# Cross-attention followed by a top-two mixture-of-experts feed-forward layer, with residuals

A Trainium2 kernel in raw Bass, and a series of changes to it. Each change is traced through the code, then its result is given.

The kernel runs five hand-written engine streams that meet only through semaphores. A list of work units (`xt`, `k`, `q`, `v`, `max`, `mt` and later kinds) passes through three PSUM banks of `WB`: PE fills a bank, DVE empties it, and `s_fill` and `s_free` count both in unit order. SP stacks high and low halves of keys and queries from `nat` into `KS` and `QS` and writes the softmax shift from `mrow` into a spare row, and ACT takes the Exp of the scores that PE weighs against `V`. Pool prepares constants, splits weights, adds the output bias, and finally gathers token rows and scatters expert results for the feed-forward tiles.

## The inputs

The reference program's inputs, by name, type and shape:

~~~text
x: float32 [4, 512, 256]
ctx_1024: float32 [4, 512, 256]
g_xattn: float32 [1]
g_ffn: float32 [1]
L0_xattn_Wq: float32 [16, 256, 16]
L0_xattn_bq: float32 [16, 16]
L0_xattn_Wk: float32 [16, 256, 16]
L0_xattn_bk: float32 [16, 16]
L0_xattn_Wv: float32 [16, 256, 16]
L0_xattn_bv: float32 [16, 16]
L0_xattn_Wo: float32 [256, 256]
L0_xattn_bo: float32 [256]
L0_ffn_gate_kernel: float32 [256, 8]
L0_ffn_w0_kernel: float32 [8, 256, 512]
L0_ffn_w1_kernel: float32 [8, 256, 512]
L0_ffn_wo_kernel: float32 [8, 512, 256]
~~~

## The kernel

This version passes the check below. Parts that the changes do not touch are left out, as marked.

~~~python
import concourse.bass as bass
from concourse import mybir
from contextlib import ExitStack
F32 = mybir.dt.float32
F16 = mybir.dt.float16
I32 = mybir.dt.int32
U32 = mybir.dt.uint32
ALU = mybir.AluOpType
ACT = mybir.ActivationFunctionType
AX_X = mybir.AxisListType.X
P = 128
EPS = 1e-5
WSCALE = 16.0
MSCALE = 256.0
def program(nc, x, ctxT, g_xattn, g_ffn, wq, bq, wk, bk, wv, bv, woT, bo, gate, w0, w1, wo, out):
    TOKENS, D = x.shape
    B, _, S = ctxT.shape
    KD = D // P
    TT = S // P
    TILES = TOKENS // P
    H = 16
    DH = D // H
    G = 4
    NG = H // G
    VW = DH + 1
    KS_ROWS = 3 * DH
    SLOTS = NG * TT
    _, NE = gate.shape
    HID = w0.shape[2]
    KH = HID // P
    REGION = TOKENS
    NT = (2 * TOKENS + NE * (P - 1)) // P
    SPARE = (NE - 1) * REGION + NT * P
    SCORE_SCALE = 1.0 / (float(DH) ** 0.5 * WSCALE * WSCALE)
    with ExitStack() as ctx:
        def sb(name, shape, dt):
            return ctx.enter_context(nc.sbuf_tensor(name, shape, dt))
        def psum(name, shape, dt=F32):
            return ctx.enter_context(nc.psum_tensor(name, shape, dt))
        def sem(name):
            return ctx.enter_context(nc.semaphore(name))
        ident = sb("ident", [P, P], F32)
        pad = sb("pad", [P, 1], F32)
        WE = sb("WE", [P, NE, 6, KD * HID], F16)
        last_expert = WE[:, NE - 1, :, :].rearrange("p a n -> p (a n)")
        X = sb("X", [P, TILES, D], F32)
# ... lines 47 to 67 left out
        QS = last_expert[:, 0:4096].rearrange("p (h s) -> p h s", h=H // 2)
        KS = sb("KS", [P, H // 2, 2, S], F16)
        V = sb("V", [P, 2, TT, H, VW], F32)
        mx = sb("mx", [P, 2, TT, G], F32)
        mrow = sb("mrow", [G, NG, S], F16)
        E = sb("E", [P, 4, 2, S], F32)
        OT = sb("OT", [P, 2, S], F32)
# ... lines 75 to 121 left out
        rows_d = nc.dram_tensor("rows_by_token", (TOKENS + P, D), F32, kind="Internal").ap()
        slot_d = nc.dram_tensor("entry_by_slot", (SPARE, 2), I32, kind="Internal").ap()
        SC = psum("SC", [P, 2, 2, S])
        PV = psum("PV", [P, S])
        NB = 3
        WB = psum("WB", [P, NB, 512])
        HB = SC
        TX, TM, YB = WB[:, 0, :], WB[:, 1, :], (WB[:, 2, :], PV)
# ... lines 130 to 188 left out
        NL = 4
# ... lines 190 to 201 left out
        s_add = sem("expert_output_added")
        slot_units = {s: [] for s in range(-1, B * SLOTS + 12)}
        def place(s, *unit):
            slot_units[s].append(unit)
        for b in range(B):
            base = SLOTS * (b - 1)
            at = (lambda o: -1) if b == 0 else (lambda o: base + o)
            for k in range(KD):
                place(at(0 + k), "xt", b, k)
            if b == 0:
                for c in range(2):
                    place(-1, "k", b, c)
            for c in range(2):
                if b:
                    place(at(2 + c), "k", b, c)
                place(at(2 + c), "q", b, c)
            for h in range(2):
                place(at(4 + h), "v", b, h)
        early = {(0, 0): (-1, -1), (0, 1): (0, 2), (0, 2): (2, 5), (0, 3): (5, 8)}
        for b in range(B):
            for g in range(NG):
                home = SLOTS * b + 4 * g
                first, last = early.get((b, g), (home - 10, home - 7))
# ... lines 225 to 240 left out
        def emptied(eng, *unit):
            eng.wait_ge(s_free, number[unit] + 1)
        def part_slot(n):
            return 3 * n + 1
        def context_slot(b):
            return SLOTS * (b - 2) + 7
        def since(i, first):
            return not isinstance(i, int) or i >= first
        def part_stage(n):
            return stage[:, 2 * (n % 2):2 * (n % 2) + 2, :, :].rearrange("p a k n -> p (a k n)")
        block = ctx.enter_context(nc.Block())
        @block.sync
        def _(sp):
# ... lines 254 to 259 left out
            for n, w in ((2, wv), (3, woT)):
                sp.dma_start(stage[:, n, :, :], w.rearrange("(k p) n -> p k n", p=P)).then_inc(s_w2, 16)
            sp.dma_start(X[:, TT:TILES, :], xr[:, TT:TILES, :]).then_inc(s_x, 16)
            for t, v in ((bv_b, bv), (bo_b, bo)):
                sp.dma_start(t[:, :], v.rearrange("(a n) -> a n", a=1).broadcast_to([P, D])).then_inc(s_small, 16)
            sp.dma_start(g32[:, :, :], gate.rearrange("(k p) n -> p k n", p=P)).then_inc(s_gate, 16)
            for n, v in enumerate((g_xattn, g_ffn)):
                sp.dma_start(gains[:, n:n + 1], v.rearrange("(a n) -> a n", a=1).broadcast_to([P, 1])).then_inc(s_small, 16)
            def stack(t, b, g):
                if b:
                    sp.wait_ge(s_score, 2 * (SLOTS * (b - 1) + TT * (g + 1)))
                elif g == 0:
                    sp.wait_ge(*(s_qpad, 2) if t == 0 else (s_kpad, 2))
                    sp.wait_ge(s_zpad, 2)
                if g == 0:
                    emptied(sp, "qk"[t], b, 1)
                for r in range(2):
                    i = 2 * g + r
                    for o, part in enumerate(((0, 0, 1), (0, 1, 0))[t]):
                        rows = slice(64 * r + DH * o, 64 * r + DH * (o + 1))
                        to = QS[rows, 2 * g:2 * g + 2, :] if t == 0 else KS[rows, 2 * g:2 * g + 2, r, :]
                        sp.dma_start(to, nat[DH * i:DH * i + DH, t, part, :, :]).then_inc(s_stack[g], 16)
            def stack_keys(b, g):
                stack(1, b, g)
            def stack_queries(b, g):
                stack(0, b, g)
            def maxima(b, g):
                emptied(sp, "mt", b, g)
                for r in range(2):
                    row = 64 * r + KS_ROWS
                    sp.dma_start(QS[row:row + 1, 2 * g:2 * g + 2, :],
                                 mrow[2 * r:2 * r + 2, g, :]).then_inc(s_mrow[g], 16)
            def store_rows(b, g):
                sp.wait_ge(s_xn2, b + 1)
                sp.dma_start(rows_d[0:TOKENS, :].rearrange("(t p) d -> p t d", p=P)[:, TT * b:TT * (b + 1), :],
                             xn[:, :, :]).then_inc(s_rows, 16)
            def clear(b, g):
                sp.wait_ge(s_empty, 1)
                sp.wait_ge(s_const, 1)
                sp.dma_start(slot_d.rearrange("(p n) a -> p n a", p=P), empty).then_inc(s_zero, 16)
                sp.dma_start(rows_d[TOKENS:TOKENS + P, :], nil).then_inc(s_zero, 16)
                sp.dma_start(out[TOKENS:TOKENS + P, :], nil).then_inc(s_zero, 16)
            def store_base(b, g):
                emptied(sp, "wo", b, 1)
                sp.dma_start(out[0:TOKENS, :].rearrange("(t p) d -> p t d", p=P)[:, TT * b:TT * (b + 1), :],
                             X[:, TT * b:TT * (b + 1), :]).then_inc(s_base, 16)
            jobs = [(-4.5, 3, clear, 0, 0)]
            for b in range(B):
                jobs.append((SLOTS * (b + 1) + 7, 2, store_rows, b, 0))
                jobs.append((SLOTS * (b + 1) + 8, 3, store_base, b, 0))
                for g in range(NG):
                    home = SLOTS * b + 4 * g
                    jobs.append((home - 12 if b else g - NG - 2, 0, stack_keys, b, g))
                    jobs.append((home - 12 if b else g - NG - 2, 0.5, stack_queries, b, g))
                    jobs.append((early.get((b, g), (0, home - 7))[1] if b or g else -3.5, 1, maxima, b, g))
            for _, _, job, b, g in sorted(jobs, key=lambda j: (j[0], j[1], j[3], j[4])):
                job(b, g)
            def load_entries(i, lane):
                at = sp.value_load(tile_s[0:1, bass.ds(i, 1)], min_val=0, max_val=SPARE - P)
                if since(i, NL):
                    sp.wait_ge(s_ids[lane], (i - lane) * (16 // NL))
                sp.dma_start(filled[:, bass.ds(i, 1), :], slot_d[bass.ds(at, P), :].rearrange(
                    "p (a c) -> p a c", a=1)).then_inc(s_ids[lane], 16)
            sp.wait_ge(s_idput, 16 * 2 * TILES)
            sp.wait_ge(s_tiles, 1)
            for i in range(NL):
# ... lines 326 to 335 left out
        def _(pool):
            steps = [0]
            def step(ins):
                steps[0] += 1
                ins.then_inc(s_pool, 1)
                pool.wait_ge(s_pool, steps[0])
            pool.dma_start(c32[:, :, :], ctxT[0].rearrange("(k p) s -> p k s", p=P)).then_inc(s_ctx, 16)
            nc.gpsimd.memset(pad[:, :], 0.0).then_inc(s_pad, 1)
            step(nc.gpsimd.memset(ident[:, :], 0.0))
            nc.gpsimd.affine_select(out=ident[:, :], in_=ident[:, :], compare_op=ALU.not_equal, fill=1.0,
                                    base=0, pattern=[[-1, P]], channel_multiplier=1).then_inc(s_ident, 1)
            pool.wait_ge(s_ident, 1)
            def pad_keys(r):
                nc.gpsimd.memset(KS[64 * r + 32:64 * r + 64, :, r, :], -MSCALE).then_inc(s_kpad, 1)
                pool.wait_ge(s_kpad, r + 1)
            def constants():
                step(nc.gpsimd.memset(ones[:, :], 1.0))
                step(nc.gpsimd.memset(earlier[:, :], 1.0))
                step(nc.gpsimd.affine_select(out=earlier[:, :], in_=earlier[:, :], compare_op=ALU.is_gt, fill=0.0,
                                             base=0, pattern=[[1, P]], channel_multiplier=-1))
                step(nc.gpsimd.iota(iota_e[:, :], pattern=[[1, NE]], base=0, channel_multiplier=0,
                                    allow_small_or_imprecise_dtypes=True))
                step(nc.gpsimd.iota(iota_t[:, :], pattern=[[1, NT]], base=0, channel_multiplier=0,
                                    allow_small_or_imprecise_dtypes=True))
                step(nc.gpsimd.iota(next_slot[:, :], pattern=[[REGION, NE]], base=0, channel_multiplier=0,
                                    allow_small_or_imprecise_dtypes=True))
                nc.gpsimd.iota(entry[:, :, :, 0], pattern=[[P, TILES], [0, 2]], base=0,
                               channel_multiplier=1).then_inc(s_const, 1)
            def load_part(n):
                e, m = divmod(n, 3)
                src = (w0, w1, wo)[m][e]
                pool.dma_start(part_stage(n).rearrange("p (k n) -> p k n", n=src.shape[1]),
                               src.rearrange("(k p) n -> p k n", p=P)).then_inc(s_we[n % 2], 16)
            def low_part(n):
                e, m = divmod(n, 3)
                if n == 0:
                    pool.wait_ge(s_wl, 3)
                    load_part(0)
                    load_part(1)
                pool.wait_ge(s_w16, n + 1)
                nc.gpsimd.tensor_tensor(WE[:, e, 2 * m + 1, :], part_stage(n), WE[:, e, 2 * m, :],
                                        ALU.subtract).then_inc(s_wsplit, 1)
                pool.wait_ge(s_wsplit, n + 1)
                load_part(n + 2)
            def low_context(b):
                pool.wait_ge(s_cth, b + 1)
                nc.gpsimd.tensor_tensor(ctl[:, :, :], c32[:, :, :], cth[:, :, :], ALU.subtract).then_inc(s_ctsplit, 1)
                if b + 1 < B:
                    pool.wait_ge(s_ctsplit, b + 1)
                    pool.dma_start(c32[:, :, :], ctxT[b + 1].rearrange("(k p) s -> p k s", p=P)).then_inc(s_ctx, 16)
            def output_bias(b):
                pool.wait_ge(s_xn, b + 1)
                if b == 0:
                    pool.wait_ge(s_bias, 1)
                rows = X[:, TT * b:TT * (b + 1), :]
                nc.gpsimd.tensor_tensor(rows, rows, bo_b[:, :].rearrange("p (a d) -> p a d", a=1).broadcast_to([P, TT, D]),
                                        ALU.add).then_inc(s_xbo, 1)
            def place_entries(b):
                pool.wait_ge(s_slot, b + 1)
                if b == 0:
                    pool.wait_ge(s_zero, 16 * 3)
                for t in range(TT * b, TT * (b + 1)):
                    for k in range(2):
                        pool.indirect_dma_start(slot_d[:, :], bass.IndirectOffsetOnAxis(slot[:, k, t:t + 1].bitcast(U32), 0),
                                                entry[:, t, k, :], None).then_inc(s_idput, 16)
            pad_keys(0)
            low_context(0)
            pad_keys(1)
            nc.gpsimd.memset(V[:, :, :, :, :], 1.0).then_inc(s_vone, 1)
            pool.wait_ge(s_vone, 1)
            step(nc.gpsimd.memset(nil, 0.0))
            step(nc.gpsimd.memset(empty, 0))
            nc.gpsimd.iota(slot_no, pattern=[[1, SPARE // P]], base=0, channel_multiplier=SPARE // P).then_inc(s_slotno, 1)
            constants()
            jobs = [(part_slot(n), 0, low_part, n) for n in range(3 * (NE - 1))]
            for b in range(B):
                if b:
                    jobs.append((context_slot(b), 1, low_context, b))
                jobs.append((SLOTS * (b - 1) + 3, 2, output_bias, b))
                if b < B - 1:
                    jobs.append((SLOTS * (b + 1) + 11, 3, place_entries, b))
            for _, _, job, arg in sorted(jobs, key=lambda j: j[0:2]):
                job(arg)
            pool.wait_ge(s_last_low, 1)
            load_part(3 * NE - 1)
            place_entries(B - 1)
            def gather(i):
                pool.wait_ge(s_ids[i % NL], 16 * (i // NL + 1))
                if i >= 2:
                    pool.wait_ge(s_tx, i - 1)
                pool.indirect_dma_start(xg[:, i % 2, :], None, rows_d[:, :], bass.IndirectOffsetOnAxis(
                    filled[:, i, 0:1].bitcast(U32), 0)).then_inc(s_xg[i % 2], 16)
            def scatter(i):
                pool.wait_ge(s_ysb, i + 1)
                if i:
                    pool.wait_ge(s_add, 16 * i)
                pool.indirect_dma_start(out[:, :], bass.IndirectOffsetOnAxis(filled[:, i, 0:1].bitcast(U32), 0),
                                        ysb[:, i % 2, :], None, compute_op=ALU.add).then_inc(s_add, 16)
            pool.wait_ge(s_rows, 16 * B)
            pool.wait_ge(s_base, 16 * B)
            pool.wait_ge(s_pv, B * SLOTS)
            LAG = 6
            for i in range(NT + LAG):
# ... lines 439 to 443 left out
        def _(act):
            def copy_output(act, q):
                act.wait_ge(s_pv, TT * (q + 1))
                if q >= 2:
                    emptied(act, "ot", (q - 2) // NG, (q - 2) % NG)
                nc.scalar.activation(OT[:, q % 2, :], PV[:, :], ACT.Copy).then_inc(s_ot, 1)
            def second_norm(b):
                act.wait_ge(s_stats2, b + 1)
                nc.scalar.activation(sd[:, TT * b:TT * (b + 1)], nw[:, 0, TT * b:TT * (b + 1)], ACT.Sqrt).then_inc(s_sqrt2, 1)
            def choice_exp(b):
                act.wait_ge(s_gap, b + 1)
                nc.scalar.activation(egap[:, :], gap[:, :], ACT.Exp).then_inc(s_egap, 1)
            def high_context(b):
                act.wait_ge(s_ctx, 16 * (b + 1))
                if b:
                    emptied(act, "v", b - 1, 1)
                nc.scalar.activation(cth[:, :, :], c32[:, :, :], ACT.Copy).then_inc(s_cth, 1)
            def high_part(n):
                e, m = divmod(n, 3)
                act.wait_ge(s_we[n % 2], 16 * (n // 2 + 1))
                nc.scalar.activation(WE[:, e, 2 * m, :], part_stage(n), ACT.Copy, scale=WSCALE).then_inc(s_whigh, 1)
                act.wait_ge(s_whigh, n + 1)
                nc.scalar.activation(part_stage(n), part_stage(n), ACT.Copy, scale=WSCALE).then_inc(s_w16, 1)
            def other_head_rows(r):
                if r == 0:
                    act.wait_ge(s_pad, 1)
                rows = slice(64 * (1 - r), 64 * (2 - r))
                nc.scalar.activation(KS[rows, :, r, :], pad[rows, 0:1].rearrange("p (a n) -> p a n", a=1).broadcast_to(
                    [64, H // 2, S]), ACT.Copy).then_inc(s_zpad, 1)
            other_head_rows(0)
            for n, t, loaded in ((0, 1, s_wk), (1, 0, s_wq)):
                act.wait_ge(loaded, 16)
                nc.scalar.activation(wh[:, t, :, :], stage[:, t, :, :], ACT.Copy, scale=WSCALE).then_inc(s_wh, 1)
                if n == 0:
                    high_context(0)
            for n, (lo, hi) in enumerate(((0, TT), (TT, TILES))):
                act.wait_ge(s_stats, hi // TT)
                nc.scalar.activation(sd[:, lo:hi], nw[:, 0, lo:hi], ACT.Sqrt).then_inc(s_sqrt, 1)
                if n == 0:
                    other_head_rows(1)
                    act.wait_ge(s_w2, 16 * 2)
                    nc.scalar.activation(wh[:, 2:4, :, :], stage[:, 2:4, :, :], ACT.Copy, scale=WSCALE).then_inc(s_wh, 1)
                    act.wait_ge(s_small, 16 * 4)
                    nc.scalar.activation(tg[:, :], gains[:, :], ACT.Tanh).then_inc(s_tanh, 1)
            high_context(1)
            act.wait_ge(s_zero, 16 * 3)
            parts = {part_slot(n): n for n in range(3 * (NE - 1))}
            contexts = {context_slot(b): b for b in range(2, B)}
            for n in range(2 * B * SLOTS):
                act.wait_ge(s_score, n + 1)
                if n >= 4:
                    act.wait_ge(s_pv, (n - 4) // 2 + 1)
                nc.scalar.activation(E[:, n % 4, :, :], SC[:, n % 2, :, :], ACT.Exp,
                                     scale=SCORE_SCALE).then_inc(s_exp, 1)
# ... lines 498 to 509 left out
            for n in range(3):
                act.wait_ge(s_we[(3 * NE - 3 + n) % 2], 16 * ((3 * NE - 3 + n) // 2 + 1))
                if n == 0:
                    emptied(act, "v", B - 1, 1)
# ... lines 514 to 517 left out
            def hidden(i, par):
                act.wait_ge(s_h, i + 1)
                if since(i, 2):
                    act.wait_ge(s_mid, i - 1)
                nc.scalar.activation(silu[:, par, :], HB[:, par, 0, :], ACT.Silu, scale=1.0 / WSCALE).then_inc(s_silu, 1)
            def output(i, par):
                act.wait_ge(s_y, i + 1)
                if since(i, 2):
                    act.wait_ge(s_add, i * 16 - 16)
                nc.scalar.activation(ysb[:, par, :], YB[par][:, 0:D], ACT.Copy,
                                     scale=filled[:, bass.ds(i, 1), 1].bitcast(F32)).then_inc(s_ysb, 1)
            def expert_step(i, par):
                if not (isinstance(i, int) and i >= NT):
                    hidden(i, par)
                if since(i, 2):
                    output(i - 2, par)
# ... lines 534 to 541 left out
        def _(dve):
            steps = [0]
            def step(ins):
                steps[0] += 1
                ins.then_inc(s_dve, 1)
                dve.wait_ge(s_dve, steps[0])
            def stats(lo, hi, ready):
                for t in range(lo, hi):
                    last = nc.vector.bn_stats(st6[:, t, :], X[:, t, :])
                step(last)
                for t in range(lo, hi):
                    last = nc.vector.bn_aggr(mv[:, t, :], st6[:, t, :])
                step(last)
                nc.vector.tensor_scalar(nw[:, 0, lo:hi], mv[:, lo:hi, 1], EPS, None, ALU.add).then_inc(ready, 1)
            def inverse_deviation(lo, hi, s_root, n):
                dve.wait_ge(s_root, n)
                v, a, r = nw[:, 0, lo:hi], nw[:, 1, lo:hi], rstd[:, lo:hi]
                step(nc.vector.reciprocal(r, sd[:, lo:hi]))
                step(nc.vector.tensor_tensor(a, r, r, ALU.mult))
                step(nc.vector.tensor_tensor(a, a, v, ALU.mult))
                step(nc.vector.tensor_scalar(a, a, -0.5, 1.5, ALU.mult, ALU.add))
                step(nc.vector.tensor_tensor(r, r, a, ALU.mult))
            def normalise(b, ready):
                if ready is s_xn2:
                    dve.wait_ge(s_fill, number["xt", min(b + 2, B - 1), 1] + 1)
                    stored = b
                else:
                    if b:
                        dve.wait_ge(s_fill, number["xt", b - 1, 1] + 1)
                    stored = b - 2
                if stored > 0:
                    dve.wait_ge(s_fill, number["xt2", stored - 1, 1] + 1)
                    dve.wait_ge(s_rows, 16 * stored)
                for t in range(TT):
                    n = TT * b + t
                    last = nc.vector.tensor_scalar(xn[:, t, :], X[:, n, :], mv[:, n, 0:1], rstd[:, n:n + 1],
                                                   ALU.subtract, ALU.mult)
                last.then_inc(ready, 1)
            def bank(n):
                return WB[:, n % NB, :]
            def split(high, low, src):
                step(nc.vector.tensor_copy(high, src))
                return nc.vector.tensor_tensor(low, src, high, ALU.subtract)
            def low_weights(which, n):
                dve.wait_ge(s_wh, n)
                nc.vector.scalar_tensor_tensor(out=wl[:, which, :, :].rearrange("p a k n -> p (a k n)"),
                                               in0=stage[:, which, :, :].rearrange("p a k n -> p (a k n)"), scalar=WSCALE,
                                               in1=wh[:, which, :, :].rearrange("p a k n -> p (a k n)"),
                                               op0=ALU.mult, op1=ALU.subtract).then_inc(s_wl, 1)
            def last_low(n):
                dve.wait_ge(s_last_high, n + 1)
                nc.vector.scalar_tensor_tensor(out=WE[:, NE - 1, 2 * n + 1, :], in0=part_stage(3 * NE - 3 + n),
                                               scalar=WSCALE, in1=WE[:, NE - 1, 2 * n, :],
                                               op0=ALU.mult, op1=ALU.subtract).then_inc(s_last_low, 1)
            def choose(b, src, n):
                if b:
# ... lines 598 to 617 left out
            def weigh_choices(b):
                dve.wait_ge(s_egap, b + 1)
                step(nc.vector.tensor_scalar(den[:, :], egap[:, :], 1.0, None, ALU.add))
                step(nc.vector.reciprocal(den[:, :], den[:, :]))
                step(nc.vector.tensor_scalar(weight[:, TT * b:TT * (b + 1), 0], den[:, :], tg[:, 1:2],
                                             1.0 / (WSCALE * WSCALE), ALU.mult, ALU.mult))
                nc.vector.tensor_tensor(weight[:, TT * b:TT * (b + 1), 1], weight[:, TT * b:TT * (b + 1), 0],
                                        egap[:, :], ALU.mult).then_inc(s_share, 1)
            def number_slots(b, src):
                ranks = src[:, 0:TT * NE].rearrange("p (t e) -> p t e", t=TT)
                step(nc.vector.tensor_tensor(slot_of[:, :, :], ranks, next_slot[:, :].rearrange(
                    "p (a e) -> p a e", a=1).broadcast_to([P, TT, NE]), ALU.add))
                for k in range(2):
                    step(nc.vector.tensor_tensor(chosen[:, :, :], slot_of[:, :, :],
                                                 pick[:, k, TT * b:TT * (b + 1), :], ALU.mult))
                    step(nc.vector.reduce_sum(slots_f[:, k, TT * b:TT * (b + 1)], chosen[:, :, :], AX_X))
                nc.vector.tensor_copy(slot[:, :, TT * b:TT * (b + 1)], slots_f[:, :, TT * b:TT * (b + 1)]).then_inc(s_slot, 1)
                dve.wait_ge(s_slot, b + 1)
                return nc.vector.tensor_tensor(next_slot[:, :], src[:, TT * NE:TT * NE + NE], next_slot[:, :], ALU.add)
            def list_tiles():
# ... lines 638 to 663 left out
                nc.vector.scalar_tensor_tensor(out=tile_s[:, :], in0=tile_f[:, 0, :], scalar=float(REGION),
                                               in1=tile_f[:, 2, :], op0=ALU.mult, op1=ALU.add).then_inc(s_tiles, 1)
            nc.vector.memset(PV[:, :], 0.0).then_inc(s_pz, 1)
            dve.wait_ge(s_x0, 16)
            stats(0, TT, s_stats)
            dve.wait_ge(s_qkbias, 16 * 2)
            step(nc.vector.tensor_scalar(bq_s[:, :, :], bq_s[:, :, :], WSCALE, None, ALU.mult))
            low_weights(slice(1, 2), 1)
            def pad_queries(r):
                nc.vector.memset(QS[64 * r + 32:64 * r + 64, :, :], 0.0).then_inc(s_qpad, 1)
            pad_queries(0)
            inverse_deviation(0, TT, s_sqrt, 1)
            normalise(0, s_xn)
            low_weights(slice(0, 1), 2)
            def empty_entries():
                dve.wait_ge(s_slotno, 1)
                nc.vector.tensor_scalar(empty[:, :, 0], slot_no, P - 1, TOKENS, ALU.bitwise_and,
                                        ALU.bitwise_or).then_inc(s_empty, 1)
            def other_preparations():
                dve.wait_ge(s_tanh, 1)
                step(nc.vector.tensor_scalar(tg16[:, :], tg[:, :], 1.0 / WSCALE, None, ALU.mult))
                nc.vector.tensor_scalar(bo_b[:, :], bo_b[:, :], tg[:, 0:1], None, ALU.mult).then_inc(s_bias, 1)
                dve.wait_ge(s_gate, 16)
                step(nc.vector.tensor_scalar(gh[:, :, :], g32[:, :, :], WSCALE, None, ALU.mult))
                nc.vector.scalar_tensor_tensor(out=gl[:, :, :].rearrange("p k n -> p (k n)"),
                                               in0=g32[:, :, :].rearrange("p k n -> p (k n)"), scalar=WSCALE,
                                               in1=gh[:, :, :].rearrange("p k n -> p (k n)"),
                                               op0=ALU.mult, op1=ALU.subtract).then_inc(s_gsplit, 1)
                dve.wait_ge(s_const, 1)
            for n, u in enumerate(order):
                kind, b = u[0], u[1]
                if n and order[n - 1] == ("mt", 0, 0):
                    other_preparations()
                    inverse_deviation(TT, TILES, s_sqrt, 2)
                if kind == "xt" and u[2] == 0 and b:
                    normalise(b, s_xn)
                if u == ("k", 0, 1):
                    pad_queries(1)
                if u == ("q", 0, 1):
                    empty_entries()
                if u == ("q", 0, 0):
                    low_weights(slice(2, 4), 3)
                if u == ("v", 0, 0):
                    dve.wait_ge(s_x, 16)
                early_stats = [("v", 0, 0), ("v", 0, 1), ("max", 0, 0, 0, 0)]
                if u in early_stats:
                    t = TT * (early_stats.index(u) + 1)
                    stats(t, t + TT, s_stats)
                if b == B - 1 and (kind, u[-1]) in (("at", 0), ("wo", 0), ("xt2", 0)):
                    last_low(("at", "wo", "xt2").index(kind))
                if kind == "xt2" and u[2] == 0:
                    inverse_deviation(TT * b, TT * (b + 1), s_sqrt2, b + 1)
                    normalise(b, s_xn2)
                dve.wait_ge(s_fill, n + 1)
                src = bank(n)
                if kind in ("xt", "at", "xt2") and n:
                    dve.wait_ge(s_free, n)
                if kind == "xt":
                    last = split(xth[:, u[2], :], xtl[:, u[2], :], src)
                elif kind in "qk":
                    t, c = "qk".index(kind), u[2]
                    if b and t == 1 and c == 0:
                        for g in range(NG):
                            dve.wait_ge(s_stack[g], 16 * 12 * b)
                    high, low = nat[:, t, 0, c, :], nat[:, t, 1, c, :]
                    step(nc.vector.tensor_scalar(high, src, bq_s[:, t, c:c + 1], None, ALU.add))
                    last = nc.vector.scalar_tensor_tensor(out=low, in0=src, scalar=bq_s[:, t, c:c + 1], in1=high,
                                                          op0=ALU.add, op1=ALU.subtract)
                elif kind == "v":
                    if b == 0:
                        dve.wait_ge(s_vone, 1)
                        dve.wait_ge(s_small, 16 * 4)
                    if b >= 2 and u[2] == 0:
                        dve.wait_ge(s_pv, SLOTS * (b - 1))
                    for tt in range(2):
                        last = nc.vector.scalar_tensor_tensor(
                            out=V[:, b % 2, 2 * u[2] + tt, :, 0:DH],
                            in0=src[:, D * tt:D * (tt + 1)].rearrange("p (h d) -> p h d", h=H), scalar=1.0 / WSCALE,
                            in1=bv_b[:, :].rearrange("p (h d) -> p h d", h=H), op0=ALU.mult, op1=ALU.add)
                elif kind == "max":
                    _, _, g, tt, j = u
                    last = nc.vector.reduce_max(mx[:, g % 2, tt, (j % 2) * 2 + j // 2:(j % 2) * 2 + j // 2 + 1],
                                                src, AX_X)
                elif kind == "mt":
                    g = u[2]
                    if b:
                        dve.wait_ge(s_mrow[g], 32 * b)
                    if b:
                        last = nc.vector.scalar_tensor_tensor(out=mrow[:, g, :], in0=WB[0:G, n % NB, :],
                                                              scalar=1.0 / MSCALE, in1=mrow[:, g, :],
                                                              op0=ALU.mult, op1=ALU.add)
                    else:
                        last = nc.vector.tensor_scalar(mrow[:, g, :], WB[0:G, n % NB, :], 1.0 / MSCALE, None, ALU.mult)
                elif kind == "ot":
                    g = u[2]
                    o = src.rearrange("p (t j w) -> p t j w", t=TT, j=G)
                    if b and g == 0:
                        dve.wait_ge(s_fill, number["at", b - 1, 1] + 1)
                    if b or g:
                        emptied(dve, "ot", b - (g == 0), (g - 1) % NG)
                    step(nc.vector.reciprocal(rec[:, :, :], o[:, :, :, DH]))
                    last = nc.vector.tensor_tensor(
# ... lines 766 to 788 left out
            def tile_split(i, par):
                dve.wait_ge(s_tx, i + 1)
                if since(i, 2):
                    dve.wait_ge(s_h, i - 1)
                nc.vector.tensor_copy(xs[:, par, 0, :], TX[:, 0:D]).then_inc(s_xhigh, 1)
                dve.wait_ge(s_xhigh, i + 1)
                nc.vector.tensor_tensor(xs[:, par, 1, :], TX[:, 0:D], xs[:, par, 0, :], ALU.subtract).then_inc(s_xs, 1)
            def middle(i, par):
                dve.wait_ge(s_silu, i + 1)
                if since(i, 2):
                    dve.wait_ge(s_tm, i - 1)
                nc.vector.tensor_tensor(mid[:, par, :], HB[:, par, 1, :], silu[:, par, :], ALU.mult).then_inc(s_mid, 1)
            def middle_split(i, par):
                dve.wait_ge(s_tm, i + 1)
                if since(i, 2):
                    dve.wait_ge(s_y, i - 1)
                nc.vector.tensor_copy(ms[:, par, 0, :], TM).then_inc(s_mhigh, 1)
                dve.wait_ge(s_mhigh, i + 1)
                nc.vector.tensor_tensor(ms[:, par, 1, :], TM, ms[:, par, 0, :], ALU.subtract).then_inc(s_ms, 1)
            def expert_step(i, par):
                if not (isinstance(i, int) and i >= NT - 1):
                    tile_split(i + 1, 1 - par)
                if since(i, 1):
                    middle_split(i - 1, 1 - par)
                if not (isinstance(i, int) and i >= NT):
                    middle(i, par)
# ... lines 815 to 823 left out
        def _(pe):
            count = [0]
            def three(dst, sh, sl, mh, ml, first, last):
                nc.tensor.matmul(dst, sh, mh, start=first, stop=False)
                nc.tensor.matmul(dst, sh, ml, start=False, stop=False)
                return nc.tensor.matmul(dst, sl, mh, start=False, stop=last)
            def unit(u):
# ... lines 831 to 834 left out
                if n >= NB:
                    pe.wait_ge(s_free, n - NB + 1)
                dst = WB[:, n % NB, :]
                if kind == "xt":
                    pe.wait_ge(s_xn, b + 1)
                    for t in range(TT):
                        last = nc.tensor.transpose(dst[:, P * t:P * (t + 1)], xn[:, t, P * u[2]:P * (u[2] + 1)], ident[:, :])
                elif kind in "qk":
                    t, c = "qk".index(kind), u[2]
                    if kind == "q":
                        emptied(pe, "xt", b, 1)
                    else:
                        pe.wait_ge(s_ctsplit, b + 1)
                    if b == 0:
                        pe.wait_ge(s_wl, 2 - t)
                    mh, ml = ((xth, xtl), (cth, ctl))[t]
                    for k in range(KD):
                        last = three(dst, wh[:, t, k, P * c:P * (c + 1)], wl[:, t, k, P * c:P * (c + 1)],
                                     mh[:, k, :], ml[:, k, :], k == 0, k == KD - 1)
                elif kind == "v":
                    if b == 0:
                        pe.wait_ge(s_wl, 3)
                    for tt in range(2):
                        tok = slice(P * (2 * u[2] + tt), P * (2 * u[2] + tt + 1))
# ... lines 859 to 910 left out
            def scores(n):
                s, pp = divmod(n, 2)
                b, s = divmod(s, SLOTS)
                g, st = divmod(s, TT)
                if (st, pp) == (0, 0):
                    pe.wait_ge(s_mrow[g], 32 * (b + 1))
                if n >= 2:
                    pe.wait_ge(s_exp, n - 1)
                for r in range(2):
                    last = nc.tensor.matmul(SC[:, n % 2, r, :], KS[:, 2 * g + pp, r, P * st:P * (st + 1)],
                                            QS[:, 2 * g + pp, :], start=True, stop=True)
                last.then_inc(s_score, 1)
            def weigh(s):
                b, q = divmod(s, SLOTS)
                g, st = divmod(q, TT)
                pe.wait_ge(s_exp, 2 * s + 2)
                if st == 0 and s:
                    pe.wait_ge(s_ot, s // TT)
                if st == 0 and g == 0:
                    emptied(pe, "v", b, 1)
                for j in range(G):
                    last = nc.tensor.matmul(PV[32 * j:32 * j + VW, :], V[:, b % 2, st, G * g + j, :],
                                            E[:, (2 * s + j // 2) % 4, j % 2, :], start=(st == 0), stop=(st == TT - 1))
                last.then_inc(s_pv, 1)
# ... lines 935 to 954 left out
            def turn_tile(i, par):
                pe.wait_ge(s_xg[par], i * 8 - 8 * par + 16)
                if since(i, 1):
                    pe.wait_ge(s_xs, i)
                for k in range(KD):
                    last = nc.tensor.transpose(TX[:, P * k:P * (k + 1)], xg[:, par, P * k:P * (k + 1)], ident[:, :])
                last.then_inc(s_tx, 1)
            def hidden(i, par, e):
                pe.wait_ge(s_xs, i + 1)
                if since(i, 2):
                    pe.wait_ge(s_mid, i - 1)
                for k in range(KD):
                    xh, xl = (xs[:, par, h, P * k:P * (k + 1)] for h in range(2))
                    for m in range(2):
                        high, low = (WE[:, bass.ds(e, 1), 2 * m + h, HID * k:HID * (k + 1)].rearrange(
                            "p a n -> p (a n)") for h in range(2))
                        last = three(HB[:, par, m, :], xh, xl, high, low, k == 0, k == KD - 1)
                last.then_inc(s_h, 1)
            def turn_middle(i, par):
                pe.wait_ge(s_mid, i + 1)
                if since(i, 1):
                    pe.wait_ge(s_ms, i)
                for k in range(KH):
                    last = nc.tensor.transpose(TM[:, P * k:P * (k + 1)], mid[:, par, P * k:P * (k + 1)], ident[:, :])
                last.then_inc(s_tm, 1)
            def output(i, par, e):
                pe.wait_ge(s_ms, i + 1)
                if since(i, 2):
                    pe.wait_ge(s_ysb, i - 1)
                for k in range(KH):
                    mh, ml = (ms[:, par, h, P * k:P * (k + 1)] for h in range(2))
                    high, low = (WE[:, bass.ds(e, 1), 4 + h, D * k:D * (k + 1)].rearrange(
                        "p a n -> p (a n)") for h in range(2))
                    last = three(YB[par][:, 0:D], mh, ml, high, low, k == 0, k == KH - 1)
                last.then_inc(s_y, 1)
            def expert(i):
                return pe.value_load(tile_e[0:1, bass.ds(i, 1)], min_val=0, max_val=NE - 1)
# ... lines 992 to 994 left out
            def expert_step(i, par):
                if not (isinstance(i, int) and i >= NT):
                    hidden(i, par, expert(i))
                if not (isinstance(i, int) and i >= NT - 1):
                    turn_tile(i + 1, 1 - par)
                if since(i, 1) and not (isinstance(i, int) and i > NT):
                    turn_middle(i - 1, 1 - par)
                if since(i, 2):
                    output(i - 2, par, expert(i - 2))
# ... lines 1004 to 1011 left out
_NAMES = ["x", "ctxT", "g_xattn", "g_ffn", "wq", "bq", "wk", "bk", "wv", "bv", "woT", "bo", "gate", "w0", "w1", "wo"]
def kernel(x, ctx_1024, g_xattn, g_ffn, L0_xattn_Wq, L0_xattn_bq, L0_xattn_Wk, L0_xattn_bk, L0_xattn_Wv, L0_xattn_bv,
# ... lines 1014 to 1018 left out
    def packed(a):
        return np.ascontiguousarray(np.asarray(a))
    B, S, D = x.shape
    H, _, DH = L0_xattn_Wq.shape
    heads = [2 * (2 * (i // 2) + c) + i % 2 for c in range(2) for i in range(H // 2)]
    def columns(w, order):
        return packed(np.asarray(w)[order].transpose(1, 0, 2).reshape(D, H * DH))
    arrays = {
# ... lines 1027 to 1039 left out
    aps = [nc.dram_tensor(f"in_{n}", arrays[n].shape, mb.dt.from_np(arrays[n].dtype), kind="ExternalInput").ap()
           for n in _NAMES]
    out = nc.dram_tensor("out", (B * S + P, D), mb.dt.float32, kind="ExternalOutput").ap()
# ... lines 1043 to 1046 left out
~~~

## The check

Each version is built for the chip and then run in the instruction-level simulator with its race detector on. The run must end, and the outputs must be finite and agree with the reference within bounds. A version can fail by a data race (a PSUM bank conflict among them), a semaphore race, a deadlock, NaN or inf, wrong values, a read of memory that it has not written, or a refusal by the build. The simulator fills memory that was never written with NaN and refuses most reads of bytes that still belong to an earlier tile.

## Change 1, to the kernel above

~~~diff
--- before.py
+++ after.py
@@ -303,15 +303,15 @@
                 emptied(sp, "wo", b, 1)
                 sp.dma_start(out[0:TOKENS, :].rearrange("(t p) d -> p t d", p=P)[:, TT * b:TT * (b + 1), :],
                              X[:, TT * b:TT * (b + 1), :]).then_inc(s_base, 16)
-            jobs = [(-4.5, 3, clear, 0, 0)]
+            jobs = [(-0.5, 3, clear, 0, 0)]
             for b in range(B):
                 jobs.append((SLOTS * (b + 1) + 7, 2, store_rows, b, 0))
                 jobs.append((SLOTS * (b + 1) + 8, 3, store_base, b, 0))
                 for g in range(NG):
                     home = SLOTS * b + 4 * g
-                    jobs.append((home - 12 if b else g - NG - 2, 0, stack_keys, b, g))
-                    jobs.append((home - 12 if b else g - NG - 2, 0.5, stack_queries, b, g))
-                    jobs.append((early.get((b, g), (0, home - 7))[1] if b or g else -3.5, 1, maxima, b, g))
+                    jobs.append((home - 12 if b else -4 + 0.6 * g, 0, stack_keys, b, g))
+                    jobs.append((home - 12 if b else -3 + 0.6 * g, 0.5, stack_queries, b, g))
+                    jobs.append((early.get((b, g), (0, home - 7))[1], 1, maxima, b, g))
             for _, _, job, b, g in sorted(jobs, key=lambda j: (j[0], j[1], j[3], j[4])):
                 job(b, g)
             def load_entries(i, lane):
@@ -675,11 +675,10 @@
             inverse_deviation(0, TT, s_sqrt, 1)
             normalise(0, s_xn)
             low_weights(slice(0, 1), 2)
-            def empty_entries():
+            def other_preparations():
                 dve.wait_ge(s_slotno, 1)
                 nc.vector.tensor_scalar(empty[:, :, 0], slot_no, P - 1, TOKENS, ALU.bitwise_and,
                                         ALU.bitwise_or).then_inc(s_empty, 1)
-            def other_preparations():
                 dve.wait_ge(s_tanh, 1)
                 step(nc.vector.tensor_scalar(tg16[:, :], tg[:, :], 1.0 / WSCALE, None, ALU.mult))
                 nc.vector.tensor_scalar(bo_b[:, :], bo_b[:, :], tg[:, 0:1], None, ALU.mult).then_inc(s_bias, 1)
@@ -692,15 +691,10 @@
                 dve.wait_ge(s_const, 1)
             for n, u in enumerate(order):
                 kind, b = u[0], u[1]
-                if n and order[n - 1] == ("mt", 0, 0):
-                    other_preparations()
-                    inverse_deviation(TT, TILES, s_sqrt, 2)
                 if kind == "xt" and u[2] == 0 and b:
                     normalise(b, s_xn)
                 if u == ("k", 0, 1):
                     pad_queries(1)
-                if u == ("q", 0, 1):
-                    empty_entries()
                 if u == ("q", 0, 0):
                     low_weights(slice(2, 4), 3)
                 if u == ("v", 0, 0):
@@ -709,6 +703,9 @@
                 if u in early_stats:
                     t = TT * (early_stats.index(u) + 1)
                     stats(t, t + TT, s_stats)
+                if n and order[n - 1] == ("mt", 0, 0):
+                    other_preparations()
+                    inverse_deviation(TT, TILES, s_sqrt, 2)
                 if b == B - 1 and (kind, u[-1]) in (("at", 0), ("wo", 0), ("xt2", 0)):
                     last_low(("at", "wo", "xt2").index(kind))
                 if kind == "xt2" and u[2] == 0:
~~~

The change lets SP run `clear` after the first `maxima`, respaces the first batch's `stack_keys` and `stack_queries`, folds `empty_entries` into `other_preparations`, and calls that after the early `stats`. Two things are to be checked: whether every semaphore awaited in `other_preparations` and `inverse_deviation` can be raised before `s_zero` is complete, and whether SP's new job order keeps each wait reachable without a cycle.

`other_preparations` awaits `s_slotno` and `s_const` from Pool, `s_tanh` from ACT and `s_gate` from a DMA that SP issues before its jobs. `inverse_deviation(TT, TILES, s_sqrt, 2)` awaits ACT's second Sqrt, which needs four increments of `s_stats`: one from `stats(0, TT)`, three from `early_stats`. ACT awaits `s_zero` only after that Sqrt, so this place holds.

SP runs keys at -4, -3.4, -2.8, -2.2, queries at -3, -2.4, -1.8, -1.2, `maxima(0, 0)` at -1 and `clear` at -0.5. `maxima` needs the `mt` bank emptied and `clear` needs `s_empty`, which DVE raises just after that unit. No cycle arises.

What decides is the block's position. `early` puts `("mt", 0, 0)` in slot -1. Batch 1 has base SLOTS * 0 = 0, and the first unit placed in slot 0 is `("xt", 1, 0)`. For that unit `normalise(b, s_xn)` now stands above the block. It reads `rstd[:, n:n + 1]` for n from TT to 2 * TT - 1, while only `inverse_deviation(0, TT, s_sqrt, 1)` has run. Those columns of `rstd` are read before any write.

Verdict: it reads memory that it has not written, or goes out of bounds.

Result: the version read memory that it had not written, or went out of bounds.

~~~text
RuntimeError: Attempt to read data for sbuf tensor rstd (id: 23) accessed memory that's uninitialized
~~~

## Change 2, to the kernel above

~~~diff
--- before.py
+++ after.py
@@ -303,15 +303,15 @@
                 emptied(sp, "wo", b, 1)
                 sp.dma_start(out[0:TOKENS, :].rearrange("(t p) d -> p t d", p=P)[:, TT * b:TT * (b + 1), :],
                              X[:, TT * b:TT * (b + 1), :]).then_inc(s_base, 16)
-            jobs = [(-4.5, 3, clear, 0, 0)]
+            jobs = [(-0.5, 3, clear, 0, 0)]
             for b in range(B):
                 jobs.append((SLOTS * (b + 1) + 7, 2, store_rows, b, 0))
                 jobs.append((SLOTS * (b + 1) + 8, 3, store_base, b, 0))
                 for g in range(NG):
                     home = SLOTS * b + 4 * g
-                    jobs.append((home - 12 if b else g - NG - 2, 0, stack_keys, b, g))
-                    jobs.append((home - 12 if b else g - NG - 2, 0.5, stack_queries, b, g))
-                    jobs.append((early.get((b, g), (0, home - 7))[1] if b or g else -3.5, 1, maxima, b, g))
+                    jobs.append((home - 12 if b else -4 + 0.6 * g, 0, stack_keys, b, g))
+                    jobs.append((home - 12 if b else -3 + 0.6 * g, 0.5, stack_queries, b, g))
+                    jobs.append((early.get((b, g), (0, home - 7))[1], 1, maxima, b, g))
             for _, _, job, b, g in sorted(jobs, key=lambda j: (j[0], j[1], j[3], j[4])):
                 job(b, g)
             def load_entries(i, lane):
@@ -675,11 +675,10 @@
             inverse_deviation(0, TT, s_sqrt, 1)
             normalise(0, s_xn)
             low_weights(slice(0, 1), 2)
-            def empty_entries():
+            def other_preparations():
                 dve.wait_ge(s_slotno, 1)
                 nc.vector.tensor_scalar(empty[:, :, 0], slot_no, P - 1, TOKENS, ALU.bitwise_and,
                                         ALU.bitwise_or).then_inc(s_empty, 1)
-            def other_preparations():
                 dve.wait_ge(s_tanh, 1)
                 step(nc.vector.tensor_scalar(tg16[:, :], tg[:, :], 1.0 / WSCALE, None, ALU.mult))
                 nc.vector.tensor_scalar(bo_b[:, :], bo_b[:, :], tg[:, 0:1], None, ALU.mult).then_inc(s_bias, 1)
@@ -699,8 +698,6 @@
                     normalise(b, s_xn)
                 if u == ("k", 0, 1):
                     pad_queries(1)
-                if u == ("q", 0, 1):
-                    empty_entries()
                 if u == ("q", 0, 0):
                     low_weights(slice(2, 4), 3)
                 if u == ("v", 0, 0):
~~~

The change moves SP's `clear` behind the first `maxima`, respaces the first batch's `stack_keys` and `stack_queries`, and fills `empty` inside `other_preparations` instead of at `("q", 0, 1)`. Two things are to be checked: whether `s_empty` can be raised without anything that waits on `s_zero`, and whether the `QS` padding and `nat` are ready before each reordered stacking job and `maxima` touches them.

`s_empty` is raised inside `other_preparations`, on the unit after `("mt", 0, 0)`, once `s_slotno` is 1. Pool raises `s_slotno` after `low_context(0)`, the paddings and the memset of `empty`; its outside need is `s_cth`, from ACT's `high_context(0)`. `s_zero` is awaited by ACT ahead of its Exp loop and by Pool in `place_entries(0)`. ACT's copies into `wh`, both Sqrts, Tanh and `high_context(1)` stand ahead of its wait. So DVE raises `s_empty` first, and the three DMAs of `clear` then bring `s_zero` to 48.

On SP, `stack_keys(0, 0)` at -4 waits for `s_kpad` 2, `s_zpad` 2 and the emptied unit `("k", 0, 1)`. `stack_queries(0, 0)` at -3 waits for `s_qpad` 2 and `("q", 0, 1)`. Every other first-batch stacking of the same kind comes later in SP's stream, so the padding and its half of `nat` are complete. With DH = 16 the stacked rows are 64r to 64r + 47, and `maxima` writes row 64r + 48, which they leave alone. `maxima(0, 0)` at -1 follows all queries and waits for its `mt` unit, so `mrow` is written.

Verdict: it passes the check.

Result: the version passed the check.

## Change 3, on top of change 2

~~~diff
--- before.py
+++ after.py
@@ -206,11 +206,11 @@
         for b in range(B):
             base = SLOTS * (b - 1)
             at = (lambda o: -1) if b == 0 else (lambda o: base + o)
-            for k in range(KD):
-                place(at(0 + k), "xt", b, k)
             if b == 0:
                 for c in range(2):
                     place(-1, "k", b, c)
+            for k in range(KD):
+                place(at(0 + k), "xt", b, k)
             for c in range(2):
                 if b:
                     place(at(2 + c), "k", b, c)
@@ -269,7 +269,7 @@
                 if b:
                     sp.wait_ge(s_score, 2 * (SLOTS * (b - 1) + TT * (g + 1)))
                 elif g == 0:
-                    sp.wait_ge(*(s_qpad, 2) if t == 0 else (s_kpad, 2))
+                    sp.wait_ge(*(s_qpad, 2) if t == 0 else (s_kpad, 1))
                     sp.wait_ge(s_zpad, 2)
                 if g == 0:
                     emptied(sp, "qk"[t], b, 1)
@@ -345,9 +345,15 @@
             nc.gpsimd.affine_select(out=ident[:, :], in_=ident[:, :], compare_op=ALU.not_equal, fill=1.0,
                                     base=0, pattern=[[-1, P]], channel_multiplier=1).then_inc(s_ident, 1)
             pool.wait_ge(s_ident, 1)
-            def pad_keys(r):
-                nc.gpsimd.memset(KS[64 * r + 32:64 * r + 64, :, r, :], -MSCALE).then_inc(s_kpad, 1)
-                pool.wait_ge(s_kpad, r + 1)
+            nc.gpsimd.memset(KS[32:64, :, :], -MSCALE).then_inc(s_vone, 1)
+            pool.wait_ge(s_vone, 1)
+            nc.gpsimd.memset(KS[96:128, :, :], -MSCALE).then_inc(s_vone, 1)
+            pool.wait_ge(s_vone, 2)
+            nc.gpsimd.memset(V[:, :, :, :, :], 1.0).then_inc(s_vone, 1)
+            pool.wait_ge(s_vone, 3)
+            step(nc.gpsimd.memset(nil, 0.0))
+            step(nc.gpsimd.memset(empty, 0))
+            nc.gpsimd.iota(slot_no, pattern=[[1, SPARE // P]], base=0, channel_multiplier=SPARE // P).then_inc(s_slotno, 1)
             def constants():
                 step(nc.gpsimd.memset(ones[:, :], 1.0))
                 step(nc.gpsimd.memset(earlier[:, :], 1.0))
@@ -369,7 +375,7 @@
             def low_part(n):
                 e, m = divmod(n, 3)
                 if n == 0:
-                    pool.wait_ge(s_wl, 3)
+                    pool.wait_ge(s_wl, 2)
                     load_part(0)
                     load_part(1)
                 pool.wait_ge(s_w16, n + 1)
@@ -398,14 +404,7 @@
                     for k in range(2):
                         pool.indirect_dma_start(slot_d[:, :], bass.IndirectOffsetOnAxis(slot[:, k, t:t + 1].bitcast(U32), 0),
                                                 entry[:, t, k, :], None).then_inc(s_idput, 16)
-            pad_keys(0)
             low_context(0)
-            pad_keys(1)
-            nc.gpsimd.memset(V[:, :, :, :, :], 1.0).then_inc(s_vone, 1)
-            pool.wait_ge(s_vone, 1)
-            step(nc.gpsimd.memset(nil, 0.0))
-            step(nc.gpsimd.memset(empty, 0))
-            nc.gpsimd.iota(slot_no, pattern=[[1, SPARE // P]], base=0, channel_multiplier=SPARE // P).then_inc(s_slotno, 1)
             constants()
             jobs = [(part_slot(n), 0, low_part, n) for n in range(3 * (NE - 1))]
             for b in range(B):
@@ -413,7 +412,7 @@
                     jobs.append((context_slot(b), 1, low_context, b))
                 jobs.append((SLOTS * (b - 1) + 3, 2, output_bias, b))
                 if b < B - 1:
-                    jobs.append((SLOTS * (b + 1) + 11, 3, place_entries, b))
+                    jobs.append((SLOTS * (b + 1) + 9, 3, place_entries, b))
             for _, _, job, arg in sorted(jobs, key=lambda j: j[0:2]):
                 job(arg)
             pool.wait_ge(s_last_low, 1)
@@ -477,7 +476,7 @@
                 if n == 0:
                     high_context(0)
             for n, (lo, hi) in enumerate(((0, TT), (TT, TILES))):
-                act.wait_ge(s_stats, hi // TT)
+                act.wait_ge(s_stats, n + 1)
                 nc.scalar.activation(sd[:, lo:hi], nw[:, 0, lo:hi], ACT.Sqrt).then_inc(s_sqrt, 1)
                 if n == 0:
                     other_head_rows(1)
@@ -669,12 +668,8 @@
             dve.wait_ge(s_qkbias, 16 * 2)
             step(nc.vector.tensor_scalar(bq_s[:, :, :], bq_s[:, :, :], WSCALE, None, ALU.mult))
             low_weights(slice(1, 2), 1)
-            def pad_queries(r):
-                nc.vector.memset(QS[64 * r + 32:64 * r + 64, :, :], 0.0).then_inc(s_qpad, 1)
-            pad_queries(0)
-            inverse_deviation(0, TT, s_sqrt, 1)
-            normalise(0, s_xn)
-            low_weights(slice(0, 1), 2)
+            for row in (32, 96):
+                nc.vector.memset(QS[row:row + 32, :, :], 0.0).then_inc(s_qpad, 1)
             def other_preparations():
                 dve.wait_ge(s_slotno, 1)
                 nc.vector.tensor_scalar(empty[:, :, 0], slot_no, P - 1, TOKENS, ALU.bitwise_and,
@@ -691,21 +686,20 @@
                 dve.wait_ge(s_const, 1)
             for n, u in enumerate(order):
                 kind, b = u[0], u[1]
-                if n and order[n - 1] == ("mt", 0, 0):
-                    other_preparations()
-                    inverse_deviation(TT, TILES, s_sqrt, 2)
                 if kind == "xt" and u[2] == 0 and b:
                     normalise(b, s_xn)
-                if u == ("k", 0, 1):
-                    pad_queries(1)
-                if u == ("q", 0, 0):
+                if u == ("xt", 0, 0):
+                    inverse_deviation(0, TT, s_sqrt, 1)
+                    normalise(0, s_xn)
+                    low_weights(slice(0, 1), 2)
+                if u == ("v", 0, 0):
                     low_weights(slice(2, 4), 3)
-                if u == ("v", 0, 0):
+                if u == ("max", 0, 0, 0, 0):
+                    other_preparations()
+                if kind == "max" and u[2:] == (0, 0, 0) and b == 0:
                     dve.wait_ge(s_x, 16)
-                early_stats = [("v", 0, 0), ("v", 0, 1), ("max", 0, 0, 0, 0)]
-                if u in early_stats:
-                    t = TT * (early_stats.index(u) + 1)
-                    stats(t, t + TT, s_stats)
+                    stats(TT, TILES, s_stats)
+                    inverse_deviation(TT, TILES, s_sqrt, 2)
                 if b == B - 1 and (kind, u[-1]) in (("at", 0), ("wo", 0), ("xt2", 0)):
                     last_low(("at", "wo", "xt2").index(kind))
                 if kind == "xt2" and u[2] == 0:
~~~

The change puts the first key units ahead of `xt`, replaces `pad_keys` with whole-row `KS` memsets counted on `s_vone`, and regroups the vector preparations and several waits. Two things are to be checked: whether the `KS` memsets and `other_head_rows` write disjoint or ordered regions, and whether `s_kpad` reaches the count that `stack` awaits.

The memsets cover `KS[32:64, :, :]` and `KS[96:128, :, :]`, both planes r of every head pair. `other_head_rows(1)` zeroes rows 0 to 63 of plane 1, and `other_head_rows(0)` rows 64 to 127 of plane 0, so each overlaps a memset. ACT waits for `s_pad`, which Pool raises before either memset. Ahead of `other_head_rows(1)` it also awaits `s_wk`, `s_ctx`, `s_wq` and `s_stats`: DMAs and DVE work, none issued behind a `KS` memset. The Trainium skill's page "Trainium Architecture — The Big Picture" says engines run in parallel and synchronise only through semaphores. ACT's zeros and Pool's -MSCALE on rows 32 to 63 of plane 1 are thus two unordered writes, and if -MSCALE lands last it spoils that plane's scores. Plane 0 has the same fault, but its memset is held by `pool.wait_ge(s_vone, 1)` until the first has finished.

`stack` waits for `s_kpad` 1, yet `pad_keys`, which raised it, is deleted: 0 against 1. SP would park there, but a deadlock shows only once every stream has stopped, and the two writes to `KS` collide before that.

Verdict: it fails with a data race.

Result: the version failed with a data race.

~~~text
RaceCondition: Single-core race (core 0)
WRITE(KS) without proper synchronization with prior op WRITE(KS) which is Pool instruction #10, but this WRITE is only synchronized with Pool instructions through #6.
Prior Instruction I-598 :  PL Memset wait:S[identity_made]>=1 out=[dt.float16@KS_set+262144:[[8192, 32], [1, 8192]]] mode=Const constant=56320  update:S[value_ones_set]++1
Current Instruction I-1237 : ACT Activation out=[dt.float16@KS_set+512:[[8192, 64], [1024, 8], [1, 512]]] in=[dt.float32@pad_set:[[1, 64], [0, 8], [0, 512]], 0, 1, 0] func=ActivationFunctionType.Copy  update:S[other_heads_rows_cleared]++1
~~~

## Change 4, on top of change 2

~~~diff
--- before.py
+++ after.py
@@ -206,11 +206,11 @@
         for b in range(B):
             base = SLOTS * (b - 1)
             at = (lambda o: -1) if b == 0 else (lambda o: base + o)
-            for k in range(KD):
-                place(at(0 + k), "xt", b, k)
             if b == 0:
                 for c in range(2):
                     place(-1, "k", b, c)
+            for k in range(KD):
+                place(at(0 + k), "xt", b, k)
             for c in range(2):
                 if b:
                     place(at(2 + c), "k", b, c)
@@ -269,7 +269,7 @@
                 if b:
                     sp.wait_ge(s_score, 2 * (SLOTS * (b - 1) + TT * (g + 1)))
                 elif g == 0:
-                    sp.wait_ge(*(s_qpad, 2) if t == 0 else (s_kpad, 2))
+                    sp.wait_ge(*(s_qpad, 2) if t == 0 else (s_kpad, 1))
                     sp.wait_ge(s_zpad, 2)
                 if g == 0:
                     emptied(sp, "qk"[t], b, 1)
@@ -345,9 +345,10 @@
             nc.gpsimd.affine_select(out=ident[:, :], in_=ident[:, :], compare_op=ALU.not_equal, fill=1.0,
                                     base=0, pattern=[[-1, P]], channel_multiplier=1).then_inc(s_ident, 1)
             pool.wait_ge(s_ident, 1)
-            def pad_keys(r):
-                nc.gpsimd.memset(KS[64 * r + 32:64 * r + 64, :, r, :], -MSCALE).then_inc(s_kpad, 1)
-                pool.wait_ge(s_kpad, r + 1)
+            def pad_keys():
+                step(nc.gpsimd.memset(KS[32:64, :, 0, :], -MSCALE))
+                nc.gpsimd.memset(KS[96:128, :, 1, :], -MSCALE).then_inc(s_kpad, 1)
+                pool.wait_ge(s_kpad, 1)
             def constants():
                 step(nc.gpsimd.memset(ones[:, :], 1.0))
                 step(nc.gpsimd.memset(earlier[:, :], 1.0))
@@ -398,9 +399,8 @@
                     for k in range(2):
                         pool.indirect_dma_start(slot_d[:, :], bass.IndirectOffsetOnAxis(slot[:, k, t:t + 1].bitcast(U32), 0),
                                                 entry[:, t, k, :], None).then_inc(s_idput, 16)
-            pad_keys(0)
+            pad_keys()
             low_context(0)
-            pad_keys(1)
             nc.gpsimd.memset(V[:, :, :, :, :], 1.0).then_inc(s_vone, 1)
             pool.wait_ge(s_vone, 1)
             step(nc.gpsimd.memset(nil, 0.0))
@@ -477,7 +477,7 @@
                 if n == 0:
                     high_context(0)
             for n, (lo, hi) in enumerate(((0, TT), (TT, TILES))):
-                act.wait_ge(s_stats, hi // TT)
+                act.wait_ge(s_stats, n + 1)
                 nc.scalar.activation(sd[:, lo:hi], nw[:, 0, lo:hi], ACT.Sqrt).then_inc(s_sqrt, 1)
                 if n == 0:
                     other_head_rows(1)
@@ -669,12 +669,8 @@
             dve.wait_ge(s_qkbias, 16 * 2)
             step(nc.vector.tensor_scalar(bq_s[:, :, :], bq_s[:, :, :], WSCALE, None, ALU.mult))
             low_weights(slice(1, 2), 1)
-            def pad_queries(r):
-                nc.vector.memset(QS[64 * r + 32:64 * r + 64, :, :], 0.0).then_inc(s_qpad, 1)
-            pad_queries(0)
-            inverse_deviation(0, TT, s_sqrt, 1)
-            normalise(0, s_xn)
-            low_weights(slice(0, 1), 2)
+            for row in (32, 96):
+                nc.vector.memset(QS[row:row + 32, :, :], 0.0).then_inc(s_qpad, 1)
             def other_preparations():
                 dve.wait_ge(s_slotno, 1)
                 nc.vector.tensor_scalar(empty[:, :, 0], slot_no, P - 1, TOKENS, ALU.bitwise_and,
@@ -691,21 +687,20 @@
                 dve.wait_ge(s_const, 1)
             for n, u in enumerate(order):
                 kind, b = u[0], u[1]
-                if n and order[n - 1] == ("mt", 0, 0):
-                    other_preparations()
-                    inverse_deviation(TT, TILES, s_sqrt, 2)
                 if kind == "xt" and u[2] == 0 and b:
                     normalise(b, s_xn)
-                if u == ("k", 0, 1):
-                    pad_queries(1)
-                if u == ("q", 0, 0):
+                if u == ("xt", 0, 0):
+                    inverse_deviation(0, TT, s_sqrt, 1)
+                    normalise(0, s_xn)
+                    low_weights(slice(0, 1), 2)
+                if u == ("v", 0, 0):
                     low_weights(slice(2, 4), 3)
-                if u == ("v", 0, 0):
+                if u == ("max", 0, 0, 0, 0):
+                    other_preparations()
+                if kind == "max" and u[2:] == (0, 0, 0) and b == 0:
                     dve.wait_ge(s_x, 16)
-                early_stats = [("v", 0, 0), ("v", 0, 1), ("max", 0, 0, 0, 0)]
-                if u in early_stats:
-                    t = TT * (early_stats.index(u) + 1)
-                    stats(t, t + TT, s_stats)
+                    stats(TT, TILES, s_stats)
+                    inverse_deviation(TT, TILES, s_sqrt, 2)
                 if b == B - 1 and (kind, u[-1]) in (("at", 0), ("wo", 0), ("xt2", 0)):
                     last_low(("at", "wo", "xt2").index(kind))
                 if kind == "xt2" and u[2] == 0:
~~~

The change puts the first key units ahead of `xt`, signals both key paddings with one `s_kpad` increment, merges the later `stats` into one call, and moves the vector preparations to other places. Two things are to be checked: whether `s_kpad` at 1 implies both `KS` memsets are complete, and whether every wait in the moved vector work can be met where it now stands.

In `pad_keys` the memset of `KS[32:64, :, 0, :]` goes through `step`, so Pool waits for `s_pool` before the memset of `KS[96:128, :, 1, :]`, which alone raises `s_kpad`. An increment attached to an engine instruction fires on its completion, as the Trainium skill's page "PSUM — Partial Sum Buffer" states. `s_kpad` 1 therefore implies both, and `stack` awaits 1. `other_head_rows` writes rows 64 to 127 of plane 0 and rows 0 to 63 of plane 1, disjoint from both memsets.

The `k` units now lead; they need `s_wl` 1, from the low weights computed before the loop, and `s_ctsplit` 1, from Pool. At `("xt", 0, 0)` DVE awaits `s_sqrt` 1, raises `s_xn` for PE and then awaits `s_wh` 2; ACT raises both awaited counts from `s_stats` 1 and loaded weights. At `("v", 0, 0)` it awaits `s_wh` 3, which follows ACT's first Sqrt. At `("max", 0, 0, 0, 0)` `other_preparations` needs Pool's constants, Tanh and `s_gate`. The single `stats(TT, TILES, s_stats)` then makes 2, matching `n + 1`, and the second Sqrt fills `sd` before `rstd` is used for batch 1.

Verdict: it passes the check.

Result: the version passed the check.
